# A change to a kernel

A Trainium2 kernel in raw Bass. Each change is traced through the code before it is run; then its result is given, and at the end why.

## The inputs

The reference program's inputs, by name, type and shape:

~~~text
x: float32 [32, 128, 256]
ctx_1024: float32 [32, 128, 256]
g_xattn: float32 [1]
g_ffn: float32 [1]
L0_xattn_Wi: float32 [256, 256]
L0_xattn_bi: float32 [256]
L0_xattn_Wg: float32 [256, 256]
L0_xattn_bg: float32 [256]
L0_xattn_A: float32 [256, 256]
L0_xattn_Bm: float32 [256, 256]
L0_xattn_Wo: float32 [256, 256]
L0_xattn_bo: float32 [256]
L0_xattn_decay: float32 [1, 16, 1]
L0_ffn_W1: float32 [1024, 256]
L0_ffn_b1: float32 [1024]
L0_ffn_W2: float32 [256, 1024]
L0_ffn_b2: float32 [256]
~~~

## The kernel

This version passes the check below. Parts that the changes do not touch are left out, as marked.

~~~python
import concourse.bass as bass
from concourse import mybir
from contextlib import ExitStack
def build(nc, x_in, x_rows_in, ctx_in, wsq_in, w1_in, w2_in, cols_in, rows_in, out):
    f32 = mybir.dt.float32
    f32r = mybir.dt.float32r
    f16 = mybir.dt.float16
    bf16 = mybir.dt.bfloat16
    i32 = mybir.dt.int32
    ALU = mybir.AluOpType
    ACT = mybir.ActivationFunctionType
    AX = mybir.AxisListType
    P = 128
    NC, _, TILES, D = x_in.shape
    K = D // P
    B = ctx_in.shape[3]
    T = ctx_in.shape[4]
# ... lines 18 to 29 left out
    assert K == 2 and T * B * K <= 512 and TILES * P == N and F % 2 == 0 and NC % 2 == 0
# ... lines 31 to 35 left out
    with ctx:
        def sb(name, shape, dt=f32):
            return ctx.enter_context(nc.sbuf_tensor(name, shape, dt))
        def sem(name):
            return ctx.enter_context(nc.semaphore(name))
# ... lines 41 to 54 left out
        bo_g, b2_g = sb("bo_g", [P, D]), sb("b2_g", [P, D])
# ... lines 56 to 69 left out
        gate_sc = sb("gate_sc", [P, 2])
# ... lines 71 to 88 left out
        r = sb("r", [P, K, B, T + 1])
        st1, mv1 = sb("st1", [P, TILES, 6]), sb("mv1", [P, TILES, 2])
        ve1, rs1 = sb("ve1", [P, TILES]), sb("rs1", [P, TILES])
        off1, shift1 = sb("off1", [P, TILES]), sb("shift1", [P, TILES])
        minus_one = sb("minus_one", [P, TILES])
        xh1 = sb("xh1", [P, TILES, D])
        ret = sb("ret", [P, K, N])
        inp = sb("inp", [P, 2, K, N])
        inp_hi, inp_lo = sb("inp_hi", [P, K, N], f32r), sb("inp_lo", [P, K, N], f32r)
        rest = sb("rest", [P, K, N])
        rest_hi, rest_lo = sb("rest_hi", [P, K, N], f32r), sb("rest_lo", [P, K, N], f32r)
        gate = sb("gate", [P, 2, K, N])
        state = sb("state", [P, 2, K, N])
        m_hi, m_lo = sb("m_hi", [P, K, B], f16), sb("m_lo", [P, K, B], f16)
# ... lines 103 to 109 stand in the diff
        xt_hi = sb("xt_hi", [P, 2, K, N], f16)
        xt_lo = sb("xt_lo", [P, 2, K, N], f16)
        hid = sb("hid", [P, 2, 2, N])
        h_hi, h_lo = sb("h_hi", [P, F, N], f16), sb("h_lo", [P, F, N], f16)
        y = sb("y", [P, 2, TILES, D])
        end_hi, end_lo = sb("end_hi", [P, F, N], f16), sb("end_lo", [P, F, N], f16)
        def bank(name):
            return ctx.enter_context(nc.psum_tensor(name, [P, 512], f32))
        pre_ps = [bank("pre_ps0"), bank("pre_ps1")]
        ret_ps, inp_ps = bank("ret_ps"), bank("inp_ps")
        hid_ps = [bank("hid_ps0"), bank("hid_ps1")]
        y_ps, att_ps = bank("y_ps"), bank("att_ps")
        cols_in_s, rows_in_s = sem("cols_in_s"), sem("rows_in_s")
        wsq_in_s = [sem(f"wsq_in{n}") for n in range(5)]
# ... lines 124 to 127 left out
        stored = [sem("stored0"), sem("stored1")]
        const_set = sem("const_set")
        idle_set = sem("idle_set")
        dve_prep = sem("dve_prep")
# ... lines 132 to 140 left out
        grown, parted, bounded = sem("grown"), sem("parted"), sem("bounded")
        bound_sum, bound_set = sem("bound_sum"), sem("bound_set")
        inv_unit_set, unit_set, scales_set = sem("inv_unit_set"), sem("unit_set"), sem("scales_set")
        mix_set = sem("mix_set")
        inp_sum, inp_set, inp_hi_set, inp_lo_set = sem("inp_sum"), sem("inp_set"), sem("inp_hi_set"), sem("inp_lo_set")
        gate_sum, gate_set = sem("gate_sum"), sem("gate_set")
        rest_set, rest_hi_set, rest_lo_set = sem("rest_set"), sem("rest_hi_set"), sem("rest_lo_set")
        m_hi_set, m_all_set, m_lo_set = sem("m_hi_set"), sem("m_all_set"), sem("m_lo_set")
        step_sum, state_set = sem("step_sum"), sem("state_set")
        s_hi_set, s_lo_set = sem("s_hi_set"), sem("s_lo_set")
        att_sum, x1_set = sem("att_sum"), sem("x1_set")
        bo_added = [sem("bo_added0"), sem("bo_added1")]
        b2_added = [sem("b2_added0"), sem("b2_added1")]
        stats2, mean2, vare2, rstd2, xh2_set = (sem(n) for n in ("stats2", "mean2", "vare2", "rstd2", "xh2_set"))
# ... lines 155 to 160 stand in the diff
        end_hid_sum, end_hid, end_h_hi, end_h_lo = (sem(n) for n in ("end_hid_sum", "end_hid", "end_h_hi", "end_h_lo"))
        end_y_sum, end_y, end_stored = sem("end_y_sum"), sem("end_y"), sem("end_stored")
        end_b2 = [sem("end_b2_0"), sem("end_b2_1")]
        def number(q):
            return 2 * q[0] + q[1] if isinstance(q[0], int) else q[0] * 2 + q[1]
        def plus(q, d):
            return (q[0], q[1] + d)
        def upto(q, per=1, k=None):
            return number(q) * per + (per if k is None else k)
        def fed(q, j):
            return upto(q, T, j + 1) - 1
        def landed(q):
            return q[0] * 16 + (q[1] // 2 + 1) * 16
        def exists(q):
            return not isinstance(q[0], int) or 0 <= q[1] < NC
        def run(body, first=None):
            for n in range(NC):
# ... lines 178 to 181 left out
        def stages(c):
            if not isinstance(c[0], int):
                return plus(c, 2), plus(c, 1), c, plus(c, -1), plus(c, -2)
            return tuple(plus(c, d) if exists(plus(c, d)) else None for d in (2, 1, 0, -1, -2))
# ... lines 186 to 189 left out
        LAST, NEXT = (0, NC - 1), (0, NC - 2)
        PAR = (NC - 1) % 2
        END_ATT, END_T, END_Y = (ret_ps, att_ps), (inp_ps, pre_ps[1 - PAR]), (inp_ps, ret_ps)
# ... lines 193 to 203 left out
        PREP = ["zero", "keep", "mx", "mx_t", "mx_d", "bound", "top", "inv", "s_ch", "bm_lo", "aw_lo",
                "a_lo", "tops_raw", "tops", "c_lo", "gpart", "wo_lo", "gmean", "thr", "gates_out"]
        PREP += [f"ternary{n}" for n in TERNARY_AT.values()]
        done = {name: n + 1 for n, name in enumerate(PREP)}
# ... lines 208 to 214 left out
        def _(sp):
            def load_norm(q):
                if exists(plus(q, -2)):
                    sp.wait_ge(xh1_set, upto(plus(q, -2)))
                    sp.wait_ge(squared, upto(plus(q, -2)))
                sp.dma_start(x_norm[:, q[1] % 2, :, :], x_rows_in[number(q)]).then_inc(x_norm_in[q[1] % 2], 16)
                sp.dma_start(cx[:, q[1] % 2, :, :, :], ctx_in[number(q)]).then_inc(cx_in[q[1] % 2], 16)
            load_norm((0, 0))
            for n in (WG, WA, BM):
                sp.dma_start(wsq[n][:, :, :], wsq_in[n]).then_inc(wsq_in_s[n], 16)
            sp.dma_start(w1_raw[:, 0, :], w1_in[:, 0, :]).then_inc(w1_in_s[0], 16)
            load_norm((0, 1))
            sp.dma_start(rows[:, :, :], rows_in).then_inc(rows_in_s, 16)
            sp.dma_start(w1_raw[:, 1, :], w1_in[:, 1, :]).then_inc(w1_in_s[1], 16)
# ... lines 229 to 235 stand in the diff
                if norm:
                    load_norm(norm)
                if chain:
                    if exists(plus(chain, -2)):
                        sp.wait_ge(x1_set, upto(plus(chain, -2)))
                    sp.dma_start(x_res[:, c[1] % 2, :, :], x_in[number(chain)]).then_inc(x_res_in[c[1] % 2], 16)
                if exists(plus(c, -3)):
                    store(plus(c, -3))
            run(body)
            store((0, NC - 3))
            store(NEXT)
            for t in range(TILES):
                sp.wait_ge(end_y, t + 1)
                sp.dma_start(out[number(LAST)][:, t, :], y[:, PAR, t, :]).then_inc(end_stored, 16)
            sp.wait_ge(stored[1 - PAR], NC // 2 * 16)
            sp.wait_ge(stored[PAR], (NC // 2 - 1) * 16)
            sp.wait_ge(end_stored, TILES * 16)
        @block.gpsimd
        def _(pool):
# ... lines 255 to 266 left out
            def rstd1_of(q):
                pool.wait_ge(mean1, upto(q))
                nc.gpsimd.tensor_tensor(ve1[:, :], mv1[:, :, 1], eps[:, :], ALU.add).then_inc(vare1, 1)
                pool.wait_ge(vare1, upto(q))
                if exists(plus(q, -1)):
# ... lines 272 to 282 left out
            def growth():
                pool.wait_ge(dve_prep, done["tops"])
# ... lines 285 to 290 left out
                nc.gpsimd.tensor_tensor(by_new[:, 0:1], by_old[:, 0:1], ones[:, 0:1], ALU.add).then_inc(grown, 1)
# ... lines 292 to 295 left out
            def bound_of(q):
                n = number(q)
                pool.wait_ge(squared, upto(q))
                if n > 0:
                    pool.wait_ge(bounded, n)
                if n > 1:
                    pool.wait_ge(bound_sum, n - 1)
                nc.gpsimd.tensor_tensor(old_part[:, :], bounds[:, 0:1].to_broadcast([P, 2]), by_old[:, :], ALU.mult)
                nc.gpsimd.tensor_tensor(new_part[:, :], sq_sum[:, q[1] % 2:q[1] % 2 + 1].to_broadcast([P, 2]), by_new[:, :],
                                        ALU.mult).then_inc(parted, 1)
                pool.wait_ge(parted, upto(q))
                nc.gpsimd.tensor_tensor(bounds[:, 0:2], old_part[:, :], new_part[:, :], ALU.add).then_inc(bounded, 1)
            def scales_of(q):
                par = q[1] % 2
                pool.wait_ge(unit_set, number(q))
                nc.gpsimd.tensor_tensor(bi_unit[:, par, :], cols[:, C_BI:C_BI + K], unit[:, par:par + 1].to_broadcast([P, K]),
# ... lines 312 to 317 stand in the diff
            pool.wait_ge(dve_prep, done["inv"])
            nc.gpsimd.tensor_scalar(S_A, inv[:, 0:1], WEIGHT_TOP, None, ALU.mult).then_inc(pool_prep, 1)
            nc.gpsimd.tensor_scalar(I_CH, pow2[:, 0:1], 1.0 / (WEIGHT_TOP * STATE_SCALE), None, ALU.mult)
            nc.gpsimd.tensor_scalar(i_a[:, :], pow2[:, 0:1], 1.0 / WEIGHT_TOP, None, ALU.mult)
            nc.gpsimd.tensor_scalar(S_WO, inv[:, 1:2], WEIGHT_TOP, None, ALU.mult)
            nc.gpsimd.tensor_scalar(S_X, inv[:, 2:3], HIDDEN_TOP / HIDDEN_SCALE, None, ALU.mult)
            nc.gpsimd.tensor_scalar(S_H, inv[:, 2:3], HIDDEN_TOP, None, ALU.mult).then_inc(pool_prep, 1)
            rstd1_of(NEXT_CHUNK)
            shift1_of(NEXT_CHUNK)
            growth()
            bound_of(CHUNK)
            bound_of(NEXT_CHUNK)
            pool.wait_ge(wsq_in_s[WA], 16)
            pool.wait_ge(bm_again, 16)
            pool.dma_start(c_sum[:, :, :], wsq[WA][:, :, :], accum_op=ALU.add).then_inc(c_added, 16)
            def body(c):
                norm, project, chain, attend, ffn = stages(c)
                peeled = c[1] if isinstance(c[0], int) else None
                if project:
                    scales_of(project)
                if norm:
                    rstd1_of(norm)
                    if peeled != 0:
# ... lines 341 to 346 stand in the diff
                                   accum_op=ALU.add).then_inc(bo_added[PAR], 16)
                if attend:
                    if chain and peeled != NC - 1:
                        pool.wait_ge(x_res_in[chain[1] % 2], landed(chain))
                    pool.wait_ge(mean2, upto(attend))
                    nc.gpsimd.tensor_tensor(ve2[:, :], mv2[:, :, 1], eps[:, :], ALU.add).then_inc(vare2, 1)
                    pool.wait_ge(vare2, upto(attend))
# ... lines 354 to 360 stand in the diff
                if chain and peeled != NC - 1:
                    if isinstance(c[0], int) and c[1] == 0:
                        pool.wait_ge(act_prep, adone["bo_b2"])
                    if not attend:
                        pool.wait_ge(x_res_in[chain[1] % 2], landed(chain))
                    pool.dma_start(x_res[:, chain[1] % 2, :, :], bo_g[:, :].unsqueeze(1).to_broadcast([P, TILES, D]),
                                   accum_op=ALU.add).then_inc(bo_added[chain[1] % 2], 16)
            run(body)
            for t in range(TILES):
                pool.wait_ge(end_mean, t + 1)
                nc.gpsimd.tensor_tensor(ve2[:, t:t + 1], mv2[:, t, 1:2], eps[:, t:t + 1], ALU.add).then_inc(end_vare, 1)
                pool.wait_ge(end_vare, t + 1)
# ... lines 373 to 379 stand in the diff
            act.dma_start(cols[:, :], cols_in).then_inc(cols_in_s, 16)
            act.dma_start(wsq[WO][:, :, :], wsq_in[WO]).then_inc(wsq_in_s[WO], 16)
            act.wait_ge(const_set, 4)
            nc.scalar.activation(unused[:, :], ones[:, 0:1], ACT.Sigmoid)
            act.wait_ge(cols_in_s, 16)
            nc.scalar.activation(gates[:, :], cols[:, C_GX:C_GX + 2], ACT.Tanh).then_inc(act_prep, 1)
            def carry(q):
                act.wait_ge(r_set, upto(q))
                nc.scalar.copy(cx2[:, :, :, 0], r[:, :, :, T]).then_inc(r_carried, 1)
            def square(q):
                act.wait_ge(cx_in[q[1] % 2], landed(q))
                if exists(plus(q, -1)):
                    act.wait_ge(r_set, upto(plus(q, -1)))
                if exists(plus(q, -2)):
# ... lines 394 to 399 left out
            def inp_out(q):
                par = q[1] % 2
                if exists(plus(q, -1)):
                    act.wait_ge(scales_set, number(q))
                    scale, bias = unit[:, par:par + 1], bi_unit[:, par, :]
# ... lines 405 to 407 left out
                for m in range(K):
                    last = nc.scalar.activation(inp[:, par, m, :].rearrange("p (t b) -> p b t", t=T),
# ... lines 410 to 413 left out
                nc.scalar.copy(inp_hi[:, :, :], inp[:, par, :, :]).then_inc(inp_hi_set, 1)
# ... lines 415 to 421 left out
            def gate_out(q):
                par = q[1] % 2
                act.wait_ge(gate_sum, upto(q))
                for m in range(K):
                    last = nc.scalar.activation(gate[:, par, m, :], ret_ps[:, m * N:(m + 1) * N], ACT.Sigmoid,
                                                bias=cols[:, C_BG + m:C_BG + m + 1],
                                                scale=inv_unit[:, par:par + 1] if exists(plus(q, -1)) else 1.0)
# ... lines 429 to 432 left out
            def norm_apply(q):
                act.wait_ge(shifted1, upto(q) - (1 if q is NEXT_CHUNK else 2))
                act.wait_ge(xh1_t, upto(plus(q, -1)))
                act.wait_ge(x_norm_in[q[1] % 2], landed(q))
# ... lines 437 to 440 left out
            def state_high(q):
                act.wait_ge(state_set, upto(q, T))
                nc.scalar.mul(s_hi[:, :, :], state[:, q[1] % 2, :, :], OUT_SCALE).then_inc(s_hi_set, 1)
            def normed_high(q):
                act.wait_ge(xh2_t, upto(q))
                nc.scalar.mul(xt_hi[:, q[1] % 2, :, :], att_ps[:, :].rearrange("p (k n) -> p k n", k=K), S_X).then_inc(xt_hi_set, 1)
            def hidden(q, p):
                act.wait_ge(hid_sum, upto(q, PAIRS, p + 1))
                if p >= 2:
                    act.wait_ge(h_lo_set, upto(q, PAIRS, p - 1))
                elif exists(plus(q, -1)):
                    act.wait_ge(h_lo_set, upto(plus(q, -1), PAIRS, PAIRS + p - 1))
                for u in range(2):
                    last = nc.scalar.activation(hid[:, p % 2, u, :], hid_ps[p % 2][:, u * N:(u + 1) * N], ACT.Relu,
                                                bias=b1_s[:, 2 * p + u:2 * p + u + 1], scale=HIDDEN_SCALE)
                last.then_inc(hid_set, 1)
# ... lines 457 to 462 stand in the diff
                                     pre_ps[q[1] % 2][:, :].rearrange("p (k n) -> p k n", k=K)[:, :, step_cols(j)],
                                     ACT.Tanh, scale=tanh_unit[:, q[1] % 2:q[1] % 2 + 1] if exists(plus(q, -1)) else I_CH
                                     ).then_inc(state_set, 1)
            def half_sum(n):
                w = (w1_raw[:, :, :].rearrange("p k n -> p (k n)") if n < 2 else
                     w2_raw[:, :, :].rearrange("p f n -> p (f n)"))
                act.wait_ge(w1_in_s[n] if n < 2 else w2_in_s, 16)
                size = F * D // 2
                return nc.scalar.activation(w_abs[:, n, :], w[:, n % 2 * size:(n % 2 + 1) * size], ACT.Abs,
                                            accum_out=gsum[:, n:n + 1])
            def scaled_high(high, weight, by):
                act.wait_ge(wsq_in_s[weight], 16)
                nc.scalar.mul(high[:, :, :], wsq[weight][:, :, :], by).then_inc(act_prep, 1)
            def side_sign(n):
                w, piece = n // QUARTERS, n % QUARTERS
                act.wait_ge(dve_prep, done["thr"])
# ... lines 479 to 482 left out
            act.wait_ge(dve_prep, done["s_ch"])
# ... lines 484 to 493 left out
            nc.scalar.mul(b2_g[:, :], rows[:, 1, :], gates[:, 1:2])
            nc.scalar.mul(bo_g[:, :], rows[:, 0, :], gates[:, 0:1]).then_inc(act_prep, 1)
            def end_state_high(t):
                act.wait_ge(state_set, upto(LAST, T, (t + 1) * (T // TILES)))
                nc.scalar.mul(s_hi[:, :, rows_of(t)], state[:, PAR, :, rows_of(t)], OUT_SCALE).then_inc(end_s_hi, 1)
            def end_normed_high(t):
                act.wait_ge(end_t, t + 1)
                nc.scalar.mul(xt_hi[:, PAR, :, rows_of(t)], END_T[t][:, 0:K * P].rearrange("p (k n) -> p k n", k=K),
# ... lines 502 to 516 left out
            def first():
# ... lines 518 to 530 left out
                nc.scalar.mul(c_hi[:, :, :], c_sum[:, :, :], S_A).then_inc(act_prep, 1)
# ... lines 532 to 534 left out
                tanh_step(CHUNK, 6)
                tanh_step(CHUNK, 7)
                carry(NEXT_CHUNK)
                square(THIRD)
            def body(c):
                norm, project, chain, attend, ffn = stages(c)
                peeled = c[1] if isinstance(c[0], int) else None
                if attend:
                    state_high(attend)
                for j in range(T):
                    if chain:
                        tanh_step(chain, j)
                    if j == 0 and project:
                        bound_out(project)
# ... lines 549 to 554 stand in the diff
                        inp_out(project)
                    if j == 5:
                        if project:
                            gate_out(project)
                        if norm:
                            carry(project)
                            square(norm)
                    if j == 6:
                        if attend:
                            normed_high(attend)
                        if norm:
                            norm_apply(norm)
                    if (peeled, j) in SIGN_AT:
                        side_sign(SIGN_AT[peeled, j])
# ... lines 569 to 583 left out
        def _(dve):
            def prep(name, ins):
                ins.then_inc(dve_prep, 1)
                dve.wait_ge(dve_prep, done[name])
            def norm_stats(q):
                dve.wait_ge(x_norm_in[q[1] % 2], landed(q))
                for t in range(TILES):
                    last = nc.vector.bn_stats(st1[:, t, :], x_norm[:, q[1] % 2, t, :])
# ... lines 592 to 597 left out
            def norm_apply(q):
                dve.wait_ge(rstd1, upto(q))
                if exists(plus(q, -1)):
# ... lines 601 to 605 left out
            def scan(q):
                dve.wait_ge(squared, upto(q))
                if exists(plus(q, -1)):
                    dve.wait_ge(r_carried, upto(plus(q, -1)))
                nc.vector.tensor_tensor_scan(r[:, :, :, :].rearrange("p k b t -> p (k b t)"),
                                             keep[:, :, :, :].rearrange("p k b t -> p (k b t)"),
                                             cx2[:, :, :, :].rearrange("p k b t -> p (k b t)"),
                                             0.0, ALU.mult, ALU.add).then_inc(r_set, 1)
# ... lines 614 to 632 left out
            def gated_state(q, j):
                par = q[1] % 2
                if j == 0:
                    before = state[:, 1 - par, :, step_cols(T - 1)]
                    if exists(plus(q, -1)):
# ... lines 638 to 640 left out
                else:
                    before = state[:, par, :, step_cols(j - 1)]
                    dve.wait_ge(state_set, upto(q, T, j))
                now = gate[:, par, :, step_cols(j)]
                if exists(plus(q, -1)):
                    if j == 0:
                        dve.wait_ge(inp_set, upto(q))
                    nc.vector.scalar_tensor_tensor(out=mix[:, :, :], in0=before, scalar=unit[:, par:par + 1],
                                                   in1=inp[:, par, :, step_cols(j)], op0=ALU.mult,
# ... lines 650 to 662 left out
                dve.wait_ge(m_all_set, fed(q, j))
                nc.vector.tensor_tensor(m_lo[:, :, :], m_all[:, :, :], m_hi[:, :, :], ALU.subtract).then_inc(m_lo_set, 1)
            def unit_of(q):
                par = q[1] % 2
                dve.wait_ge(bound_set, number(q))
                nc.vector.tensor_scalar(inv_unit[:, par:par + 1].bitcast(i32), inp_bound[:, :].bitcast(i32), 0x7F800000, None,
                                        ALU.bitwise_and).then_inc(inv_unit_set, 1)
                dve.wait_ge(inv_unit_set, number(q))
                nc.vector.reciprocal(unit[:, par:par + 1], inv_unit[:, par:par + 1]).then_inc(unit_set, 1)
            def state_low(q):
                dve.wait_ge(s_hi_set, upto(q))
                nc.vector.scalar_tensor_tensor(out=s_lo[:, :, :], in0=state[:, q[1] % 2, :, :], scalar=OUT_SCALE,
                                               in1=s_hi[:, :, :], op0=ALU.mult, op1=ALU.subtract).then_inc(s_lo_set, 1)
# ... lines 676 to 691 stand in the diff
                for t in range(TILES):
                    last = nc.vector.bn_aggr(mv2[:, t, :], st2[:, t, :])
                last.then_inc(mean2, 1)
# ... lines 695 to 701 stand in the diff
                dve.wait_ge(xt_hi_set, upto(q))
                nc.vector.scalar_tensor_tensor(out=xt_lo[:, q[1] % 2, :, :], in0=att_ps[:, :].rearrange("p (k n) -> p k n", k=K),
                                               scalar=S_X, in1=xt_hi[:, q[1] % 2, :, :],
                                               op0=ALU.mult, op1=ALU.subtract).then_inc(xt_lo_set, 1)
            def hidden_low(q, p):
                dve.wait_ge(h_hi_set, upto(q, PAIRS, p + 1))
                nc.vector.tensor_tensor(h_lo[:, 2 * p:2 * p + 2, :], hid[:, p % 2, :, :],
                                        h_hi[:, 2 * p:2 * p + 2, :], ALU.subtract).then_inc(h_lo_set, 1)
            def finish(q):
                dve.wait_ge(b2_added[q[1] % 2], landed(q))
                if exists(plus(q, -2)):
# ... lines 713 to 719 stand in the diff
                nc.vector.scalar_tensor_tensor(out=s_lo[:, :, rows_of(t)], in0=state[:, PAR, :, rows_of(t)],
                                               scalar=OUT_SCALE, in1=s_hi[:, :, rows_of(t)],
# ... lines 722 to 739 stand in the diff
                nc.vector.scalar_tensor_tensor(out=xt_lo[:, PAR, :, rows_of(t)],
                                               in0=END_T[t][:, 0:K * P].rearrange("p (k n) -> p k n", k=K),
                                               scalar=S_X, in1=xt_hi[:, PAR, :, rows_of(t)],
                                               op0=ALU.mult, op1=ALU.subtract).then_inc(end_xt_lo, 1)
            def end_hidden_low(t, h):
                dve.wait_ge(end_h_hi, 2 * t + h + 1)
                nc.vector.tensor_tensor(end_lo[:, 4 * h:4 * h + 4, rows_of(t)],
                                        hid[:, h, :, :].rearrange("p u n -> p (u n)").rearrange("p (u n) -> p u n", u=4),
                                        end_hi[:, 4 * h:4 * h + 4, rows_of(t)], ALU.subtract).then_inc(end_h_lo, 1)
            def end_finish(t):
                dve.wait_ge(end_b2[t], 16)
# ... lines 751 to 757 stand in the diff
                prep(f"{name}_lo", nc.vector.scalar_tensor_tensor(out=part[:, :, :], in0=wsq[weight][:, :, :],
                                                                  scalar=by, in1=high, op0=ALU.mult,
                                                                  op1=ALU.subtract))
            def scan_half(k):
                return nc.vector.tensor_tensor_scan(r[:, k, :, :].rearrange("p b t -> p (b t)"),
                                                    keep[:, k, :, :].rearrange("p b t -> p (b t)"),
                                                    cx2[:, k, :, :].rearrange("p b t -> p (b t)"),
                                                    0.0, ALU.mult, ALU.add)
            prep("zero", nc.vector.memset(keep[:, :, :, :], 0.0))
            norm_stats((0, 0))
            norm_mean((0, 0))
            dve.wait_ge(cols_in_s, 16)
            for k in range(K):
                last = nc.vector.tensor_scalar(keep[:, k, :, 1:T + 1], keep[:, k, :, 1:T + 1],
                                               cols[:, C_DECAY + k:C_DECAY + k + 1], None, ALU.add)
# ... lines 773 to 783 left out
            dve.wait_ge(x_norm_in[1], landed(NEXT_CHUNK))
            nc.vector.bn_stats(st1[:, 0, :], x_norm[:, 1, 0, :])
            dve.wait_ge(pe_prep, 1)
            prep("mx_t", nc.vector.tensor_reduce(mx_t[:, :], att_ps[0:3, 0:P], AX.X, ALU.max))
            prep("mx_d", nc.vector.tensor_scalar(mx_d[:, :], ident[0:3, 0:3], mx_t[:, :], None, ALU.mult))
            nc.vector.bn_stats(st1[:, 1, :], x_norm[:, 1, 1, :]).then_inc(stats1, 1)
            dve.wait_ge(pe_prep, 2)
            nc.vector.tensor_scalar(top[:, 0:2], y_ps[:, 0:2], 2.0 ** -60, None, ALU.max)
            prep("bound", nc.vector.tensor_scalar(top[:, 2:3], y_ps[:, 2:3], HIDDEN_BOUND, None, ALU.add))
# ... lines 793 to 807 left out
            nc.vector.tensor_scalar(bounds[:, 2:3], BI_TOP, 1.0, 1.0 / MIXED_TOP, ALU.add, ALU.mult)
            prep("tops", nc.vector.tensor_scalar(WI_TOP, WI_TOP, NORMED_BOUND / MIXED_TOP, None, ALU.mult))
            def gates_of_columns():
                dve.wait_ge(act_prep, adone["gates"])
                nc.vector.tensor_scalar(gate_sc[:, 0:1], pow2[:, 1:2], 1.0 / (WEIGHT_TOP * OUT_SCALE), gates[:, 0:1],
                                        ALU.mult, ALU.mult)
                nc.vector.tensor_scalar(gate_sc[:, 1:2], pow2[:, 2:3], 1.0 / HIDDEN_TOP, gates[:, 1:2], ALU.mult, ALU.mult)
                prep("gates_out", nc.vector.tensor_scalar(b1_s[:, :], cols[:, C_B1:C_B1 + F], S_H, None, ALU.mult))
            def sums_of_partition():
                dve.wait_ge(act_prep, adone["sums"])
                prep("gpart", nc.vector.tensor_reduce(gpart[:, :], gsum[:, :].rearrange("p (w h) -> p w h", w=2),
                                                                  AX.X, ALU.add))
            def threshold():
                dve.wait_ge(pe_prep, 3)
                prep("gmean", nc.vector.tensor_scalar(thr[:, :], y_ps[:, 0:2], 1.0 / (F * P * D), Q_EPS,
                                                      ALU.mult, ALU.add))
                prep("thr", nc.vector.tensor_scalar(thr[:, :], thr[:, :], 0.5, None, ALU.mult))
            def ternary(n):
# ... lines 826 to 828 left out
                nc.vector.scalar_tensor_tensor(out=quarter((w1_q, w2_q)[w], piece), in0=raw, scalar=thr[:, w:w + 1],
                                               in1=side_of(n), op0=ALU.is_gt, op1=ALU.min).then_inc(dve_prep, 1)
# ... lines 831 to 854 left out
            def body(c):
                norm, project, chain, attend, ffn = stages(c)
                peeled = c[1] if isinstance(c[0], int) else None
                for j in range(T):
                    if chain:
                        gated_state(chain, j)
                    if j == 0:
                        if norm and peeled != 1:
                            norm_stats(norm)
                        if peeled == 1:
                            scan(project)
                        if project:
                            unit_of(project)
                        if attend:
                            state_low(attend)
                        if norm and peeled != 1:
                            norm_mean(norm)
# ... lines 872 to 884 stand in the diff
                            norm_stats(norm)
                            norm_mean(norm)
                    if j == 3:
                        if attend:
                            x1_stats(attend)
                        if ffn:
                            hidden_low(ffn, 1)
                        if attend:
                            x1_mean(attend)
                    if j == 4:
                        if project:
                            inp_low(project)
                        if ffn:
                            hidden_low(ffn, 2)
                    if attend and j == (4 if peeled == NC - 1 else 5):
                        x1_apply(attend)
                    if j == 5:
                        if ffn:
                            hidden_low(ffn, 3)
                    if j == 6:
                        if norm:
                            scan(norm)
# ... lines 907 to 914 stand in the diff
                        if j == 7:
                            end_residual(0)
                    if (peeled, j) in TERNARY_AT:
                        ternary(TERNARY_AT[peeled, j])
            run(body, first)
            end_state_low(1)
            end_apply(0)
            hidden_low(NEXT, 0)
            end_residual(1)
            hidden_low(NEXT, 1)
            end_normed_low(0)
            end_apply(1)
            hidden_low(NEXT, 2)
            hidden_low(NEXT, 3)
# ... lines 929 to 931 left out
            finish(NEXT)
# ... lines 933 to 937 left out
        def _(pe):
# ... lines 939 to 976 left out
            def inp_product(q):
                pe.wait_ge(ret_set, upto(q))
                if exists(plus(q, -1)):
# ... lines 980 to 990 left out
            def from_inp(q, m):
                if m == 0 and exists(plus(q, -2)):
                    pe.wait_ge(state_set, upto(plus(q, -2), T))
                high, low = (c_hi, c_lo) if exists(plus(q, -1)) else (bm_hi, bm_lo)
# ... lines 995 to 1016 left out
            def output_product(q, t):
# ... lines 1018 to 1021 left out
                for n, (s, w, k) in enumerate(terms):
                    last = nc.tensor.matmul(att_ps[:, t * D:(t + 1) * D], s[:, k, cut], w[:, k, :],
# ... lines 1024 to 1026 left out
            def x1_t(q):
                pe.wait_ge(xh2_set, upto(q))
                for t in range(TILES):
                    for k in range(K):
                        last = nc.tensor.transpose(att_ps[:, k * N + t * P:k * N + (t + 1) * P],
                                                   xh2[:, t, k * P:(k + 1) * P], ident[:, :])
                last.then_inc(xh2_t, 1)
            def hidden_product(q, p):
# ... lines 1035 to 1038 left out
                elif exists(plus(q, -1)):
                    pe.wait_ge(hid_set, upto(plus(q, -1), PAIRS, PAIRS + p - 1))
                par = q[1] % 2
                for u in range(2):
                    cut = slice((2 * p + u) * P, (2 * p + u + 1) * P)
                    terms = [(v, k) for k in range(K) for v in (xt_hi, xt_lo)]
                    for n, (v, k) in enumerate(terms):
                        last = nc.tensor.matmul(hid_ps[p % 2][:, u * N:(u + 1) * N], w1_q[:, k, cut], v[:, par, k, :],
                                                start=n == 0, stop=n == len(terms) - 1)
                last.then_inc(hid_sum, 1)
            def y_product(q, f):
                if f == 0 and exists(plus(q, -1)):
                    pe.wait_ge(y_set, upto(plus(q, -1)))
                pe.wait_ge(h_lo_set, upto(q, PAIRS, f // 2 + 1))
                for t in range(TILES):
                    for h in (h_hi, h_lo):
                        last = nc.tensor.matmul(y_ps[:, t * D:(t + 1) * D], h[:, f, t * P:(t + 1) * P], w2_q[:, f, :],
                                                start=f == 0 and t == 0 and h is h_hi,
                                                stop=f == F - 1 and h is h_lo, skip_group_check=True)
                if f == F - 1:
                    last.then_inc(y_sum, 1)
            def end_output(t):
# ... lines 1061 to 1064 left out
                for n, (h, w, k) in enumerate(terms):
                    last = nc.tensor.matmul(END_ATT[t][:, 0:D], h[:, k, rows_of(t)], w[:, k, :],
                                            start=n == 0, stop=n == len(terms) - 1)
                last.then_inc(end_att, 1)
            def end_transpose(t):
                pe.wait_ge(end_xh, t + 1)
                for k in range(K):
                    last = nc.tensor.transpose(END_T[t][:, k * P:(k + 1) * P], xh2[:, t, k * P:(k + 1) * P], ident[:, :])
                last.then_inc(end_t, 1)
            def end_hidden_product(t, h):
# ... lines 1075 to 1079 left out
                for u in range(4):
                    terms = [(v, k) for k in range(K) for v in (xt_hi, xt_lo)]
                    for n, (v, k) in enumerate(terms):
                        last = nc.tensor.matmul(hid_ps[h][:, u * P:(u + 1) * P],
                                                w1_q[:, k, (4 * h + u) * P:(4 * h + u + 1) * P], v[:, PAR, k, rows_of(t)],
# ... lines 1085 to 1108 left out
            pe.wait_ge(dve_prep, done["mx"])
            nc.tensor.transpose(att_ps[0:3, 0:P], mx[:, :], ident[:, :]).then_inc(pe_prep, 1)
            keep_warm(WARM["mx"])
            pe.wait_ge(dve_prep, done["mx_d"])
            nc.tensor.matmul(y_ps[:, 0:3], ones[0:3, :], mx_d[:, :], start=True, stop=True).then_inc(pe_prep, 1)
# ... lines 1114 to 1117 left out
            pe.wait_ge(dve_prep, done["bm_lo"])
# ... lines 1119 to 1121 left out
            pe.wait_ge(dve_prep, done["aw_lo"])
            from_rest((0, 0)).then_inc(step_sum, 1)
            def first():
                pe.wait_ge(dve_prep, done["a_lo"])
# ... lines 1126 to 1140 left out
                pe.wait_ge(dve_prep, done["gpart"])
                nc.tensor.matmul(y_ps[:, 0:2], ones[:, :], gpart[:, :], start=True, stop=True).then_inc(pe_prep, 1)
                step(CHUNK, 6)
                pe.wait_ge(dve_prep, done["c_lo"])
# ... lines 1145 to 1148 left out
            def body(c):
                norm, project, chain, attend, ffn = stages(c)
                peeled = c[1] if isinstance(c[0], int) else None
                for j in range(T):
                    if chain:
                        step(chain, j)
                    if ffn and j < PAIRS:
                        if peeled == 2 and j in (0, 2):
                            pe.wait_ge(dve_prep, done[f"ternary{(2, 3)[j // 2]}"])
                        hidden_product(ffn, j)
                    if j == 0 and project:
                        normed_t(project)
                    if j < TILES and attend:
                        if peeled == 1 and j == 0:
                            pe.wait_ge(dve_prep, done["wo_lo"])
                        output_product(attend, j)
                    if j == 2 and project:
                        inp_product(project)
                    if j == 4 and ffn:
                        if peeled == 2:
                            pe.wait_ge(dve_prep, done[f"ternary{QUARTERS + 1}"])
                        y_product(ffn, 2)
                        y_product(ffn, 3)
                    if j == 4 and project:
                        gate_product(project)
                    if ffn:
                        for f in {3: (0, 1), 5: (4, 5), 6: (6, 7)}.get(j, ()):
                            if peeled == 2 and f % 2 == 0:
                                pe.wait_ge(dve_prep, done[f"ternary{QUARTERS + f // 2}"])
                            y_product(ffn, f)
                    if j == 5 and attend:
                        x1_t(attend)
                    if j == 6 and peeled == NC - 1:
# ... lines 1182 to 1188 left out
                    if peeled == 0 and j == 2:
                        pe.wait_ge(dve_prep, done["gpart"])
                        nc.tensor.matmul(y_ps[:, 0:2], ones[:, :], gpart[:, :], start=True,
                                         stop=True).then_inc(pe_prep, 1)
                    if peeled == 1 and j in (2, 3, 5, 6, 7):
# ... lines 1194 to 1216 left out
def kernel(x, ctx_1024, g_xattn, g_ffn, L0_xattn_Wi, L0_xattn_bi, L0_xattn_Wg, L0_xattn_bg, L0_xattn_A,
# ... lines 1218 to 1221 left out
    P, T = 128, 8
    x, ctx = np.asarray(x), np.asarray(ctx_1024)
    B, S, D = x.shape
    NC, K, TILES = S // T, D // P, T * B // P
# ... lines 1226 to 1233 left out
    arrays = {
        "x_in": x.reshape(B, NC, TILES, STEPS, D).transpose(1, 3, 0, 2, 4).reshape(NC, P, TILES, D),
        "x_rows_in": x.reshape(B, NC, T, D).transpose(1, 0, 2, 3).reshape(NC, TILES, P, D).transpose(0, 2, 1, 3),
        "ctx_in": ctx.reshape(B, NC, T, K, P).transpose(1, 4, 3, 0, 2),
# ... lines 1238 to 1247 left out
    args.append(nc.dram_tensor("y_out", (NC, P, TILES, D), mybir.dt.float32, kind="ExternalOutput").ap())
    build(nc, *args)
    result = run_bass_kernel_spmd(nc, [arrays], core_ids=[0]).results[0]["y_out"]
    return np.ascontiguousarray(result.reshape(NC, STEPS, B, TILES, D).transpose(2, 0, 3, 1, 4).reshape(B, S, D))
~~~

## The check

Each version is built for the chip and then run in the instruction-level simulator with its race detector on. The run must end, and the outputs must be finite and agree with the reference within bounds. A version can fail by a data race, a semaphore race, a deadlock, NaN or inf, wrong values, a read of memory that it has not written, or a refusal by the build. The simulator fills memory that was never written with NaN and refuses most reads of bytes that still belong to an earlier tile. The race detector takes semaphore waits and drains, with what follows from them, as order. Queue order serves between TensorE's matmuls and transposes, except in the row-tile case below; on another engine it does not order a compute instruction's write after an earlier compute instruction's read, whatever the distance. It also counts as data races, when nothing orders them, two engines on one PSUM bank and 32-partition quadrant, reads included; two matmuls from different row tiles of one tiling mode into one bank and quadrant; and two Pool instructions in which different Q7 cores both read or both write the same 16 partitions, the cores being counted from each operand's start partition. A wait on an engine's compute instruction covers its earlier compute instructions. Most reads of SBUF or PSUM bytes last written under another tensor's name are refused, padding included.

## Change 1, to the kernel above

~~~diff
--- before.py
+++ after.py
@@ -103,7 +103,7 @@
         m_all = sb("m_all", [P, K, B])
         mix = sb("mix", [P, K, B])
         s_hi, s_lo = sb("s_hi", [P, K, N], f16), sb("s_lo", [P, K, N], f16)
-        x1 = sb("x1", [P, 2, TILES, D])
+        x1 = sb("x1", [P, 3, TILES, D])
         st2, mv2 = sb("st2", [P, TILES, 6]), sb("mv2", [P, TILES, 2])
         ve2, rs2 = sb("ve2", [P, TILES]), sb("rs2", [P, TILES])
         xh2 = sb("xh2", [P, TILES, D])
@@ -155,6 +155,7 @@
         xh2_t, xt_hi_set, xt_lo_set = sem("xh2_t"), sem("xt_hi_set"), sem("xt_lo_set")
         hid_sum, hid_set, h_hi_set, h_lo_set = sem("hid_sum"), sem("hid_set"), sem("h_hi_set"), sem("h_lo_set")
         y_sum, y_set = sem("y_sum"), sem("y_set")
+        x1_added = [sem("x1_added0"), sem("x1_added1")]
         end_s_hi, end_s_lo, end_att, end_x1 = (sem(n) for n in ("end_s_hi", "end_s_lo", "end_att", "end_x1"))
         end_stats, end_mean, end_vare, end_rstd = (sem(n) for n in ("end_stats", "end_mean", "end_vare", "end_rstd"))
         end_xh, end_t, end_xt_hi, end_xt_lo = (sem(n) for n in ("end_xh", "end_t", "end_xt_hi", "end_xt_lo"))
@@ -229,7 +230,7 @@
             sp.dma_start(w2_raw[:, :, :], w2_in).then_inc(w2_in_s, 16)
             sp.dma_start(c_sum[:, :, :], wsq_in[BM]).then_inc(bm_again, 16)
             def store(q):
-                sp.wait_ge(y_set, upto(q))
+                sp.wait_ge(*((x1_added[q[1] % 2], landed(q)) if q[1] < NC - 2 else (y_set, upto(q))))
                 sp.dma_start(out[number(q)], y[:, q[1] % 2, :, :]).then_inc(stored[q[1] % 2], 16)
             def body(c):
                 norm, project, chain, attend, ffn = stages(c)
@@ -312,6 +313,11 @@
                                         ALU.mult)
                 nc.gpsimd.tensor_tensor(tanh_unit[:, par:par + 1], inv_unit[:, par:par + 1], i_a[:, :],
                                         ALU.mult).then_inc(scales_set, 1)
+            def add_x1(q):
+                pool.wait_ge(y_set, upto(q))
+                pool.wait_ge(b2_added[q[1] % 2], landed(q))
+                pool.dma_start(y[:, q[1] % 2, :, :], x1[:, q[1] % 3, :, :],
+                               accum_op=ALU.add).then_inc(x1_added[q[1] % 2], 16)
             rstd1_of((0, 0))
             pool.wait_ge(xh1_set, 1)
             whole_low("wg", wg_hi, wg_lo, WG)
@@ -341,6 +347,8 @@
                         shift1_of(norm)
                     if not attend:
                         bound_of(norm)
+                if exists(plus(c, -3)):
+                    add_x1(plus(c, -3))
                 if peeled == NC - 1:
                     pool.wait_ge(x_res_in[PAR], landed(LAST))
                     pool.dma_start(x_res[:, PAR, :, :], bo_g[:, :].unsqueeze(1).to_broadcast([P, TILES, D]),
@@ -354,7 +362,7 @@
                     nc.gpsimd.tensor_tensor(rs2[:, :], ve2[:, :], minus_half[:, :], ALU.pow).then_inc(rstd2, 1)
                     pool.wait_ge(const_set, 5)
                     pool.wait_ge(xh2_set, upto(attend))
-                    pool.dma_start(x1[:, attend[1] % 2, :, :], b2_g[:, :].unsqueeze(1).to_broadcast([P, TILES, D]),
+                    pool.dma_start(x1[:, attend[1] % 3, :, :], b2_g[:, :].unsqueeze(1).to_broadcast([P, TILES, D]),
                                    accum_op=ALU.add).then_inc(b2_added[attend[1] % 2], 16)
                     if norm:
                         bound_of(norm)
@@ -373,7 +381,7 @@
                 nc.gpsimd.tensor_tensor(rs2[:, t:t + 1], ve2[:, t:t + 1], minus_half[:, t:t + 1],
                                         ALU.pow).then_inc(end_rstd, 1)
                 pool.wait_ge(end_xh, t + 1)
-                pool.dma_start(x1[:, PAR, t, :], b2_g[:, :], accum_op=ALU.add).then_inc(end_b2[t], 16)
+                pool.dma_start(x1[:, LAST[1] % 3, t, :], b2_g[:, :], accum_op=ALU.add).then_inc(end_b2[t], 16)
         @block.scalar
         def _(act):
             act.dma_start(wsq[WI][:, :, :], wsq_in[WI]).then_inc(wsq_in_s[WI], 16)
@@ -457,6 +465,12 @@
             def hidden_high(q, p):
                 act.wait_ge(hid_set, upto(q, PAIRS, p + 1))
                 nc.scalar.copy(h_hi[:, 2 * p:2 * p + 2, :], hid[:, p % 2, :, :]).then_inc(h_hi_set, 1)
+            def y_out(q):
+                if exists(plus(q, -2)):
+                    act.wait_ge(stored[q[1] % 2], landed(plus(q, -2)))
+                act.wait_ge(y_sum, upto(q))
+                nc.scalar.mul(y[:, q[1] % 2, :, :], y_ps[:, :].rearrange("p (t d) -> p t d", t=TILES),
+                              gate_sc[:, 1:2]).then_inc(y_set, 1)
             def tanh_step(q, j):
                 act.wait_ge(step_sum, upto(q, T, j + 1))
                 nc.scalar.activation(state[:, q[1] % 2, :, step_cols(j)],
@@ -549,6 +563,10 @@
                     if j in HIDDEN_SLOTS and ffn:
                         hidden(ffn, HIDDEN_SLOTS.index(j))
                         hidden_high(ffn, HIDDEN_SLOTS.index(j))
+                    if j == 1 and exists(plus(c, -3)):
+                        if peeled == 3:
+                            act.wait_ge(dve_prep, done["gates_out"])
+                        y_out(plus(c, -3))
                     if j == T // TILES and peeled == NC - 1:
                         end_state_high(0)
                     if j == 3 and project:
@@ -676,16 +694,16 @@
             def residual(q):
                 par = q[1] % 2
                 dve.wait_ge(bo_added[par], landed(q))
-                if exists(plus(q, -2)):
-                    dve.wait_ge(y_set, upto(plus(q, -2)))
+                if exists(plus(q, -3)):
+                    dve.wait_ge(x1_added[(q[1] - 3) % 2], landed(plus(q, -3)))
                 dve.wait_ge(att_sum, upto(q))
-                nc.vector.scalar_tensor_tensor(out=x1[:, par, :, :], in0=att_ps[:, :].rearrange("p (t d) -> p t d", t=TILES),
+                nc.vector.scalar_tensor_tensor(out=x1[:, q[1] % 3, :, :], in0=att_ps[:, :].rearrange("p (t d) -> p t d", t=TILES),
                                                scalar=gate_sc[:, 0:1], in1=x_res[:, par, :, :],
                                                op0=ALU.mult, op1=ALU.add).then_inc(x1_set, 1)
             def x1_stats(q):
                 dve.wait_ge(x1_set, upto(q))
                 for t in range(TILES):
-                    last = nc.vector.bn_stats(st2[:, t, :], x1[:, q[1] % 2, t, :])
+                    last = nc.vector.bn_stats(st2[:, t, :], x1[:, q[1] % 3, t, :])
                 last.then_inc(stats2, 1)
                 dve.wait_ge(stats2, upto(q))
             def x1_mean(q):
@@ -695,7 +713,7 @@
             def x1_apply(q):
                 dve.wait_ge(rstd2, upto(q))
                 for t in range(TILES):
-                    last = nc.vector.tensor_scalar(xh2[:, t, :], x1[:, q[1] % 2, t, :], mv2[:, t, 0:1], rs2[:, t:t + 1],
+                    last = nc.vector.tensor_scalar(xh2[:, t, :], x1[:, q[1] % 3, t, :], mv2[:, t, 0:1], rs2[:, t:t + 1],
                                                    ALU.subtract, ALU.mult)
                 last.then_inc(xh2_set, 1)
             def normed_low(q):
@@ -713,7 +731,7 @@
                     dve.wait_ge(stored[q[1] % 2], landed(plus(q, -2)))
                 dve.wait_ge(y_sum, upto(q))
                 nc.vector.scalar_tensor_tensor(out=y[:, q[1] % 2, :, :], in0=y_ps[:, :].rearrange("p (t d) -> p t d", t=TILES),
-                                               scalar=gate_sc[:, 1:2], in1=x1[:, q[1] % 2, :, :],
+                                               scalar=gate_sc[:, 1:2], in1=x1[:, q[1] % 3, :, :],
                                                op0=ALU.mult, op1=ALU.add).then_inc(y_set, 1)
             def end_state_low(t):
                 dve.wait_ge(end_s_hi, t + 1)
@@ -722,18 +740,18 @@
                                                op0=ALU.mult, op1=ALU.subtract).then_inc(end_s_lo, 1)
             def end_residual(t):
                 dve.wait_ge(bo_added[PAR], landed(LAST))
-                dve.wait_ge(y_set, upto((0, NC - 3)))
+                dve.wait_ge(x1_added[(NC - 4) % 2], landed((0, NC - 4)))
                 dve.wait_ge(end_att, t + 1)
-                nc.vector.scalar_tensor_tensor(out=x1[:, PAR, t, :], in0=END_ATT[t][:, 0:D], scalar=gate_sc[:, 0:1],
+                nc.vector.scalar_tensor_tensor(out=x1[:, LAST[1] % 3, t, :], in0=END_ATT[t][:, 0:D], scalar=gate_sc[:, 0:1],
                                                in1=x_res[:, PAR, t, :], op0=ALU.mult, op1=ALU.add).then_inc(end_x1, 1)
                 dve.wait_ge(end_x1, t + 1)
-                nc.vector.bn_stats(st2[:, t, :], x1[:, PAR, t, :]).then_inc(end_stats, 1)
+                nc.vector.bn_stats(st2[:, t, :], x1[:, LAST[1] % 3, t, :]).then_inc(end_stats, 1)
                 dve.wait_ge(end_stats, t + 1)
                 nc.vector.bn_aggr(mv2[:, t, :], st2[:, t, :]).then_inc(end_mean, 1)
             def end_apply(t):
                 dve.wait_ge(end_rstd, t + 1)
                 dve.wait_ge(xh2_t, upto(NEXT))
-                nc.vector.tensor_scalar(xh2[:, t, :], x1[:, PAR, t, :], mv2[:, t, 0:1], rs2[:, t:t + 1],
+                nc.vector.tensor_scalar(xh2[:, t, :], x1[:, LAST[1] % 3, t, :], mv2[:, t, 0:1], rs2[:, t:t + 1],
                                         ALU.subtract, ALU.mult).then_inc(end_xh, 1)
             def end_normed_low(t):
                 dve.wait_ge(end_xt_hi, t + 1)
@@ -751,7 +769,7 @@
                 dve.wait_ge(stored[PAR], (NC // 2 - 1) * 16)
                 dve.wait_ge(end_y_sum, t + 1)
                 nc.vector.scalar_tensor_tensor(out=y[:, PAR, t, :], in0=END_Y[t][:, 0:D], scalar=gate_sc[:, 1:2],
-                                               in1=x1[:, PAR, t, :], op0=ALU.mult, op1=ALU.add).then_inc(end_y, 1)
+                                               in1=x1[:, LAST[1] % 3, t, :], op0=ALU.mult, op1=ALU.add).then_inc(end_y, 1)
             def scaled_low(name, high, part, weight, by):
                 dve.wait_ge(act_prep, adone[name])
                 high = high[:, :, :] if high.dtype == f16 else high[:, :, :].bitcast(f32)
@@ -872,13 +890,9 @@
                     if j == 1:
                         if project:
                             retain(project)
-                        if peeled == NC - 1:
-                            finish(plus(c, -3))
                         if ffn:
                             hidden_low(ffn, 0)
                     if j == 2:
-                        if exists(plus(c, -3)) and peeled != NC - 1:
-                            finish(plus(c, -3))
                         if attend:
                             residual(attend)
                         if peeled == 1:
@@ -907,8 +921,6 @@
                     if j == 7:
                         if attend:
                             normed_low(attend)
-                        if ffn and peeled == NC - 1:
-                            finish(ffn)
                     if peeled == NC - 1:
                         if j == 5:
                             end_state_low(0)
~~~

### Trace

1. The diff in order.
- `x1` grows from 2 to 3 slots, one more [TILES, D] f32 slot (2 KiB per partition for TILES=2, D=256).
- New semaphores `x1_added[0..1]`.
- SP `store` waits on `x1_added[q % 2]` for q < NC-2, else on `y_set`.
- Pool gains `add_x1`: an accumulating DMA of `x1[q % 3]` into `y[q % 2]`.
- Pool body calls `add_x1(plus(c, -3))`, and the `b2_g` DMAs use `% 3`.
- ACT gains `y_out`, which reads `y_ps` and `gate_sc`, writes `y` and increments `y_set`. Its body calls it at j == 1 for c-3.
- DVE `residual`, `x1_stats`, `x1_apply`, `finish` and the end functions use `% 3`. `residual` and `end_residual` wait on `x1_added`.
- DVE body loses three `finish` calls: c-3 at j == 1 (last body), c-3 at j == 2 (the others), and `finish(ffn)` at j == 7 of the last body.

2. Is the modulus 3 consistent across stages? `run` starts with `for n in range(NC):`; its next four lines are left out. If chunks are the pairs (0, n), as `LAST, NEXT = (0, NC - 1), (0, NC - 2)` and the `peeled` tests suggest, q[1] is the chunk number. Chunk 5 then uses slot 2 in `residual`, the b2 DMA and `add_x1` alike. Negative indices are removed by `exists`. On this reading the slots agree.

3. Can `residual` overwrite an `x1` slot too early? Chunk 4 takes slot 1, last used by chunk 1. `dve.wait_ge(x1_added[(q[1] - 3) % 2], landed(plus(q, -3)))` with q=4 waits for `x1_added[1]` >= 16, the completion of the add DMA that read slot 1. The earlier `x1_apply(1)` read precedes it through `xh2_set`, the b2 DMA and `b2_added`. The slot is free.

4. Is `x1` complete when added? `add_x1` waits for `b2_added[q[1] % 2]` at `landed(q)`, so residual and b2 are both in it. It also waits for `y_set`, so the y bytes exist. The DMA is issued from Pool, where the Trainium skill's DMA page allows accumulation, and both sides are f32 SBUF. The added instruction is legal.

5. Is `y_out` ordered? It waits `stored` for q-2 before overwriting the y slot, and `y_sum` before reading `y_ps`. PE's next chunk waits `y_set` in `y_product` at f == 0 before writing that bank. `gate_sc` comes from DVE: body 3, where chunk 0 is first scaled, waits `dve_prep` at `done["gates_out"]`, a later DVE instruction than both `gate_sc` writes. A PSUM read with a per-partition scale is an ordinary ACTIVATE form. This closes.

6. Could two increments meet one wait on `x1_added`? The DVE wait for chunk q-3 stands in body q+1 at j == 2. The next increment of that parity is for chunk q-1, which needs `y_sum(q-1)`, hence `hidden_low(ffn, 1)` to `(ffn, 3)` issued by DVE after that wait at j >= 3. SP's wait for q-3 precedes the store that `y_out(q-1)` waits for. Both waits are ordered before the next increment.

7. Does a middle body progress? In body 10, `y_out(7)` needs `y_sum(7)`, made in body 9 at j == 6, and `stored` for 5, whose store SP issues in body 8. Pool then adds chunk 7, PE starts `y_product(8, 0)` at j == 3 once `y_set` reaches 8, and DVE `residual(9)` needs the add of chunk 6 from body 9. No cycle appears here.

8. Which chunks are finished at the tail? `add_x1` and `y_out` run for c-3 in bodies c=3..NC-1, thus for chunks 0..NC-4. The old code had, in the last body, `finish(plus(c, -3))` for NC-4 and `if ffn and peeled == NC - 1: finish(ffn)`, where ffn = c-2 = NC-3. After the loop came `finish(NEXT)` for NC-2 and the end functions for LAST. The second call is removed. Does anything replace it for NC-3? `y_out` and `add_x1` are new names, so unchanged left-out lines cannot call them, and their only calls in the diff take `plus(c, -3)`. On Pool, `run(body)` is followed at once by the `for t in range(TILES)` end loop. A left-out DVE `finish` of NC-3 would have duplicated the old j == 7 call. Nothing produces y of chunk NC-3.

9. What follows, in values? `y_set` gains NC-3 increments from `y_out`. PE's `y_product(NEXT, 0)` waits `pe.wait_ge(y_set, upto(plus(q, -1)))`, with plus(q, -1) = (0, NC-3), so it needs NC-2. The only further increment is `finish(NEXT)`, which first waits `dve.wait_ge(y_sum, upto(q))`, given only by the last matmul of `y_product(NEXT)`. PE waits for DVE and DVE for PE.

10. Is SP affected as well? After its loop, `store((0, NC - 3))` has q[1] < NC-2, so it waits for `x1_added[(NC-3) % 2]` at `landed`, that is ((NC-3)//2+1)*16. The last add of that parity is chunk NC-5, which leaves the count 16 short. SP stops there, and no end store is issued.

11. Weighing: the steady-state accesses examined are ordered, the riskiest being the slot reuse closed by the `x1_added` wait. The missing tail for chunk NC-3 leaves two unmet waits on every schedule, so the run is expected to hang after the last body, with no earlier fault found.

Verdict before the run: it deadlocks (chance of passing: 3 in 100).

### Result

The version deadlocked.

~~~text
DeadlockException: Deadlock detected!
simulate(): machine quiescent with 8 timeline(s) still parked — deadlock:
  Core 0: DVE waits for ACT, ACT waits for PE, PE waits for DVE.
  Core 0: DVE is stuck at I-3529 (TensorTensor, kernel.py:764): end_h_hi (Sem199) is 0 and must be >= 1. ACT I-1820 (TensorCopy, kernel.py:529) would add 1, but comes 5 instructions after I-1814, where ACT is stuck; 3 more instructions would add to it.
  Core 0: ACT is stuck at I-1814 (EventSemaphore, just before kernel.py:525): end_hid_sum (Sem197) is 0 and must be >= 1. PE I-7558 (Matmult, kernel.py:1095) would add 1, but comes 25 instructions after I-7531, where PE is stuck; 3 more instructions would add to it.
  Core 0: PE is stuck at I-7531 (EventSemaphore, just before kernel.py:1067): y_set (Sem182) is 13 and must be >= 14. DVE I-3537 (TensorScalarPtr, kernel.py:733) would add 1, but comes 4 instructions after I-3529, where DVE is stuck.
  Core 0: SP is stuck at I-177 (DMACopy, kernel.py:234): x1_added1 (Sem184) is 96 and must be >= 112. Everything found on this core that adds to it has run; PL I-671 (DMACopy, kernel.py:319) is the last in program order.
  Core 0: PL is stuck at I-7698 (EventSemaphore, just after kernel.py:384): barrier_Pool_Activation_PE_DVE_SP_gather (Sem96) is 0 and must be >= 4. ACT I-7689 (Drain, just after kernel.py:529) would add 1, but comes 26 instructions after I-1814, where ACT is stuck; 3 more instructions would add to it.
~~~

## Trying a fix

Steps 8 to 10 found this: chunk NC-3 has no y. PE's `y_set` is 13 and needs 14; SP's `x1_added1` is 96 and needs 112. A repair must supply `y_out` and `add_x1` for that chunk, keeping the work off DVE as the change intends.

~~~diff
--- before.py
+++ after.py
@@ -375,4 +375,5 @@
                                    accum_op=ALU.add).then_inc(bo_added[chain[1] % 2], 16)
             run(body)
+            add_x1((0, NC - 3))
             for t in range(TILES):
                 pool.wait_ge(end_mean, t + 1)
@@ -568,4 +569,6 @@
                             act.wait_ge(dve_prep, done["gates_out"])
                         y_out(plus(c, -3))
+                    if j == 7 and peeled == NC - 1:
+                        y_out(ffn)
                     if j == T // TILES and peeled == NC - 1:
                         end_state_high(0)
~~~

At j == 7 ACT needs `y_sum` of chunk NC-3, which PE gives at j == 6 before its end work; `y_set` then reaches 14. Pool's extra add brings `x1_added1` to 112, so SP stores. The new waits could close a cycle only through left-out tail lines, and a race or value fault hidden by the deadlock may still show. Slots, counts and y reuse agree as printed, so passing is likely. Chance of passing: 85 in 100.

The patched version passed the check.

The pass confirms that chunk NC-3 now gets its y from `y_out` and `add_x1`, so the patch cures the fault and keeps that work off DVE. The patched version was not run on a chip. Pool's end loop now starts only after that `y_set`. The add could likely stand after the loop instead. Neither hunk was tested alone.

## Why change 1 failed

The deciding rule is the code's own counting: a wait for a total passes only if some call supplies each increment. Before the change the last body's `finish(ffn)` on DVE gave `y_set` its increment for chunk NC-3, and `store` waited for that same semaphore. A chip would hang too (not run): the Trainium skill's page on debugging hangs names unsatisfiable semaphore waits as a cause.

The trace in hindsight. The verdict was right, for the real cause. Step 8 decided it, and the counting in steps 9 and 10 holds.

A false statement is in step 9: "PE waits for DVE and DVE for PE". DVE does not reach the `y_sum` wait of `finish(NEXT)`. It stops earlier, at I-3529 on `end_h_hi`, and the ring is DVE, ACT, PE.

Step 2 rested on the left-out lines of `run`, and step 8 inferred that unchanged lines hold no other call. The final count of 13 settles the latter, and the patched version supports the slot reuse of steps 3 to 6. The second stall, on SP, is gone in the patched version because Pool now adds `x1` for chunk NC-3 too.

To carry over. When a pipelined stage moves to another engine and its old calls are deleted, list the chunk that each old call handled, the peeled last body included. Then recount every semaphore total that the tail waits for.
